# A change to a kernel

A Trainium2 kernel in raw Bass. Each change is traced through the code before it is run; then its result is given, and at the end why.

## The inputs

From the reference program:

~~~python
kernel_name = 'mk_decoder_preln_d1_seqx_r8_6d1da4'
~~~

The reference program's inputs, by name, type and shape:

~~~text
x: float32 [4, 512, 128]
ctx_1024: float32 [4, 77, 128]
mask_BxS2_ik0: int32 [4, 77]
L0_attn_Wq: float32 [128, 128]
L0_attn_bq: float32 [128]
L0_attn_Wk: float32 [128, 128]
L0_attn_bk: float32 [128]
L0_attn_Wv: float32 [128, 128]
L0_attn_bv: float32 [128]
L0_attn_Wo: float32 [128, 128]
L0_attn_bo: float32 [128]
L0_xattn_Wq: float32 [128, 128]
L0_xattn_bq: float32 [128]
L0_xattn_Wk: float32 [128, 128]
L0_xattn_bk: float32 [128]
L0_xattn_Wv: float32 [128, 128]
L0_xattn_bv: float32 [128]
L0_ffn_gate_weight: float32 [8, 128]
L0_ffn_w_gate: float32 [8, 64, 128]
L0_ffn_w_up: float32 [8, 64, 128]
L0_ffn_w_down: float32 [8, 128, 64]
L0_ffn_ws_gate: float32 [128, 128]
L0_ffn_ws_up: float32 [128, 128]
L0_ffn_ws_down: float32 [128, 128]
~~~

## The kernel

This version passes the check below. Parts that the changes do not touch are left out, as marked.

~~~python
import struct
from contextlib import ExitStack
import concourse.bass as bass
from concourse import mybir
ALU = mybir.AluOpType
ACT = mybir.ActivationFunctionType
AX_X = mybir.AxisListType.X
F32 = mybir.dt.float32
BF16 = mybir.dt.bfloat16
I32 = mybir.dt.int32
U32 = mybir.dt.uint32
P = 128
B = 4
# ... lines 14 to 19 left out
FC = 5
# ... lines 21 to 23 left out
KM = 96
KS = ROWX + NPART
KMX = ROWX + NPART
KSX = ROWX + 2 * NPART
SCALE = float(DK) ** -0.5
# ... lines 29 to 34 stand in the diff
PIECES = ([[(g, 0, 0)] for g in range(4)]
          + [[(g, 1, 0), (g, 3, 384)] for g in range(4)]
          + [[(0, 2, 0), (1, 2, 256)], [(2, 2, 0), (3, 2, 256)]])
SETS = [(0, 4), (4, 8), (8, 10)]
GROUPS = [(half, e) for half in range(2) for e in range(2)]
TPG = len(PIECES)
TILES = TPG * len(GROUPS)
POOL_TILES = (0, 5, 9)
def head(half, e, g):
    return 8 * half + 2 * g + e
def on_pool(t):
    return t % TPG in POOL_TILES
def applied_before(t, pool):
    return sum(on_pool(x) == pool for x in range(t + 1))
POOL_N, DVE_N = applied_before(TILES - 1, True), applied_before(TILES - 1, False)
def decoder_layer(nc, x, ctx_in, mask, wq, wk, wv, wo, wxq, wxk, wxv, bias_cols, bias_rows,
                  wg, wu, wd, gate, ident, diag, decay, sel, iota, out):
    x_v = x.rearrange("b (t p) d -> b p t d", p=P)
    out_v = out.rearrange("b (t p) d -> b p t d", p=P)
    ctx = ExitStack()
    with ctx:
# ... lines 56 to 62 stand in the diff
        mask_scr = nc.dram_tensor("mask_scr", (NPART, B, P), BF16, kind="Internal").ap()
        mx_scr = nc.dram_tensor("mx_scr", (NPART * H, N), BF16, kind="Internal").ap()
        mxx_scr = nc.dram_tensor("mxx_scr", (NPART * H, N), BF16, kind="Internal").ap()
        kx_scr = nc.dram_tensor("kx_scr", (NPART, P, NK), BF16, kind="Internal").ap()
        w_sb = sb("w_sb", [P, 7, P])
# ... lines 68 to 70 left out
        wg_sb = sb("wg_sb", [P, FC * P])
        wu_sb = sb("wu_sb", [P, FC * P])
        wd_sb = sb("wd_sb", [P, FC, P])
# ... lines 74 to 85 left out
        mask_i = sb("mask_i", [B, NK], I32)
        mask_s = sb("mask_s", [B, 2, P])
        mask_b = sb("mask_b", [B, NPART, P], BF16)
# ... lines 89 to 110 left out
        at = sb("at", [P, NT, P])
# ... lines 112 to 153 left out
        hm = sb("hm", [P, FC, N])
        yo = sb("yo", [P, NT, P])
        bank = [ctx.enter_context(nc.psum_tensor(f"bank{i}", [P, N], F32)) for i in range(8)]
# ... lines 157 to 159 left out
        c_bank = bank[5:7]
        x_bank = bank[7]
        w_in = sem("w_in")
        mask_in = sem("mask_in")
        set_up = sem("set_up")
# ... lines 165 to 171 stand in the diff
        s_tr = sem("s_tr")
        s_proj = sem("s_proj")
        s_split = sem("s_split")
        scr_out = sem("scr_out")
        stack_in = sem("stack_in")
        max_ready = sem("max_ready")
        mb_free = [sem("mb_free0"), sem("mb_free1")]
        mx_split = sem("mx_split")
        mx_tr = sem("mx_tr")
        max_row = sem("max_row")
        sc_ready = sem("sc_ready")
        exp_done = sem("exp_done")
        dec_dve = sem("dec_dve")
        dec_pool = sem("dec_pool")
        pv_done = sem("pv_done")
# ... lines 187 to 192 stand in the diff
        c_ready = sem("c_ready")
        c_free = [sem("c_free0"), sem("c_free1")]
        x_split = sem("x_split")
        xscr_out = sem("xscr_out")
        xk_in = sem("xk_in")
        xq_in = sem("xq_in")
        xmx_split = sem("xmx_split")
        xmax_row = sem("xmax_row")
        xpv_done = sem("xpv_done")
        xb_ready = sem("xb_ready")
        xb_free = sem("xb_free")
        x_norm = sem("x_norm")
        g_sig = sem("g_sig")
        g_step = sem("g_step")
        tanh_done = sem("tanh_done")
        gate_done = sem("gate_done")
# ... lines 209 to 214 stand in the diff
        def _(sp):
            sp.dma_start(mask_i[:, :], mask).then_inc(mask_in, 16)
            for i, w in enumerate((wq, wk, wv, wo, wxq, wxk, wxv)):
                sp.dma_start(w_sb[:, i, :], w).then_inc(w_in, 16)
            for i in range(4):
# ... lines 220 to 228 left out
            sp.dma_start(dec[:, 2, 256:512], decay[:, 0:256]).then_inc(w_in, 16)
            sp.dma_start(sel_f[:, :, :], sel).then_inc(w_in, 16)
            sp.dma_start(iota_sb[:, :], iota).then_inc(w_in, 16)
            sp.dma_start(gate_sb[:, :], gate).then_inc(w_in, 16)
            sp.dma_start(wd_sb[:, :, :], wd.rearrange("c f h -> f c h")).then_inc(w_in, 16)
# ... lines 234 to 248 stand in the diff
                        sp.dma_start(Qs[row:row + DK, :, :],
                                     q_scr[i].rearrange("(h d) t -> d h t", d=DK)).then_inc(stack_in, 16)
# ... lines 251 to 295 stand in the diff
            sp.dma_start(mask_scr.rearrange("i b k -> b i k"), mask_b[:, :, :]).then_inc(mask_out, 16)
            sp.wait_ge(mask_out, 16)
            with sp.Fori(0, B) as b:
                load_x(b)
                load_ctx(b)
                s_dmas(b)
                s_max_rows(b)
                mask_row(b)
                x_keys(b)
# ... lines 305 to 311 stand in the diff
                pool.memset(stack[0:ROWX, :, :].bitcast(F32), 0.0)
            pool.memset(Vs[:, :, :, :], 0.0)
            pool.memset(Vx[:, :, :], 0.0)
            pool.memset(combT[:, :], 0.0)
            for part in (mx_part, mxx_part, comb_part):
                pool.memset(part[:, :, :, :], 0.0)
            pool.memset(eps_sb[:, :], EPS)
            pool.memset(half_pow[:, :], -0.5).then_inc(preset, 1)
            pool.wait_ge(preset, 1)
            for e in range(2):
                pool.memset(Vs[:, :, e:H:2, 16 + 8 * e:24 + 8 * e], 1.0)
                pool.memset(Vx[:, e:H:2, 16 + 8 * e:24 + 8 * e], 1.0).then_inc(preset, 1)
# ... lines 324 to 347 stand in the diff
                s_norm_step(b)
                decay_tiles(b)
                x_norm_step(b, 0)
                x_norm_step(b, 1)
        @block.scalar
        def _(act):
            act.wait_ge(w_in, 16 * N_W)
# ... lines 355 to 434 stand in the diff
                s_max_row(b)
                s_exps(b)
                s_at(b)
                c_keys(b)
# ... lines 439 to 443 left out
        def _(dve):
# ... lines 445 to 465 left out
            dve.tensor_copy(sel_b[:, :, :], sel_f[:, :, :]).then_inc(set_up, 1)
            def carry(i):
                dve.memset(spare[0:1, i:i + 1], 0.0)
            def norm(src, st, m, r, dst, steps, at, scale_sem, scale_at):
# ... lines 470 to 504 stand in the diff
                    for t in range(NT):
                        last = dve.tensor_tensor(Vs[:, t, e:H:2, DK * e:DK * e + DK], src[:, t], bv, ALU.add)
# ... lines 507 to 545 stand in the diff
                                             v[:, :, DK * e:DK * e + DK].rearrange("p (t g) d -> p t g d", g=4),
                                             d[:, :, e:e + 1].rearrange("p (t g) o -> p t g o", g=4)
                                             .broadcast_to([P, NT, 4, DK]), ALU.mult)
                last.then_inc(free, 1)
# ... lines 550 to 657 stand in the diff
                s_front(b)
                s_max(b)
                s_decay(b)
                s_tail(b)
# ... lines 662 to 665 left out
                routing(b)
                experts(b)
        @block.tensor
        def _(pe):
# ... lines 670 to 701 stand in the diff
                last.then_inc(mx_tr, 1)
# ... lines 703 to 711 stand in the diff
                    last = mm(sc_bank[t % 2][:, c:c + w], Ks[0:KS, h, P * kt:P * kt + P],
                              Qs[0:KS, h, P * kt:N])
                last.then_inc(sc_ready, 1)
# ... lines 715 to 724 stand in the diff
                    w = N - P * kt
                    last = mm(s_bank[32 * g:32 * g + 32, P * kt:N], Vs[:, kt, h, :], Ps[:, i, c:c + w],
                              start=(e == 0 and kt == 0), stop=(e == 1 and kt == 2))
# ... lines 728 to 785 stand in the diff
                            u = 17 + 4 * s + g
                            ps = c_use(b, u)
                            h = head(s // 2, s % 2, g)
# ... lines 789 to 839 stand in the diff
                                  start=c == 0, stop=c == FC - 1)
                last.then_inc(down_done, 1)
            pe.wait_ge(w_in, 16 * N_W)
            pe.wait_ge(mask_in, 48)
            pe.wait_ge(preset, 3)
            pe.wait_ge(set_up, 1)
# ... lines 846 to 852 stand in the diff
                            s_scores(b, TPG * (s // 3) + i)
                    if s:
                        s_values(b, s - 1)
                s_tail(b)
# ... lines 857 to 861 left out
def kernel(**inputs):
# ... lines 863 to 891 left out
    out = nc.dram_tensor("out", (B, N, P), F32, kind="ExternalOutput").ap()
    decoder_layer(nc, out=out, **args)
    return run(nc, [arrays], core_ids=[0]).results[0]["out"]
~~~

## The check

Each version is built for the chip and then run in the instruction-level simulator with its race detector on. The run must end, and the outputs must be finite and agree with the reference within bounds. A version can fail by a data race, a semaphore race, a deadlock, NaN or inf, wrong values, a read of memory that it has not written, or a refusal by the build. The simulator fills memory that was never written with NaN and refuses most reads of bytes that still belong to an earlier tile.

## Change 1, to the kernel above

~~~diff
--- before.py
+++ after.py
@@ -29,6 +29,7 @@
 EPS = 1e-5
 ROUTE = 2.5
 TWO_ONES = struct.unpack("f", struct.pack("I", 0x3F803F80))[0]
+START = 1
 FAR = -1e30
 MAX_TILES = [(qt, h, n) for qt in range(NT) for n in [4 // (qt + 1) if qt < 2 else 1] for h in range(0, H, n)]
 XMAX_TILES = [(qt, h, n) for qt in range(NT) for h, n in ((0, 6), (6, 5), (11, 5))]
@@ -56,7 +57,10 @@
         def sb(name, shape, dt=F32):
             return ctx.enter_context(nc.sbuf_tensor(name, shape, dt))
         def sem(name):
-            return ctx.enter_context(nc.semaphore(name))
+            s = ctx.enter_context(nc.semaphore(name))
+            counted.append(s)
+            return s
+        counted = []
         q_scr = nc.dram_tensor("q_scr", (NPART, P, N), BF16, kind="Internal").ap()
         k_scr = nc.dram_tensor("k_scr", (NPART, P, N), BF16, kind="Internal").ap()
         qx_scr = nc.dram_tensor("qx_scr", (NPART, P, N), BF16, kind="Internal").ap()
@@ -165,7 +169,7 @@
         mask_ready = sem("mask_ready")
         mask_out = sem("mask_out")
         preset = sem("preset")
-        mask_rows = sem("mask_rows")
+        counted.clear()
         x_in = sem("x_in")
         s_ln = sem("s_ln")
         s_rstd = sem("s_rstd")
@@ -187,6 +191,7 @@
         sb_free = sem("sb_free")
         n_tr = sem("n_tr")
         s_norm = sem("s_norm")
+        mask_rows = sem("mask_rows")
         ctx_in_s = sem("ctx_in_s")
         x_ln = sem("x_ln")
         x_rstd = sem("x_rstd")
@@ -209,6 +214,11 @@
         down_done = sem("down_done")
         y_ready = sem("y_ready")
         y_out = sem("y_out")
+        with nc.Block() as start:
+            @start.sync
+            def _(sp):
+                for s in counted:
+                    sp.sem_inc(s, START)
         N_W = 7 + 4 + 3 + 11
         block = ctx.enter_context(nc.Block())
         @block.sync
@@ -234,15 +244,15 @@
             sp.dma_start(wg_sb[:, :], wg).then_inc(mask_in, 16)
             sp.dma_start(wu_sb[:, :], wu).then_inc(mask_in, 16)
             def load_x(b):
-                sp.wait_ge(s_ln, 3 * b)
-                sp.wait_ge(s_rstd, 3 * b)
+                sp.wait_ge(s_ln, START + 3 * b)
+                sp.wait_ge(s_rstd, START + 3 * b)
                 sp.dma_start(xin[:, :, :], x_v[b]).then_inc(x_in, 16)
             def s_dmas(b):
-                sp.wait_ge(sc_ready, TILES * b)
-                sp.wait_ge(s_split, 6 * b + 6)
+                sp.wait_ge(sc_ready, START + TILES * b)
+                sp.wait_ge(s_split, START + 6 * b + 6)
                 sp.dma_start(q_scr.rearrange("i r t -> r i t"), q_part[:, :, :]).then_inc(scr_out, 16)
                 sp.dma_start(k_scr.rearrange("i r t -> r i t"), k_part[:, :, :]).then_inc(scr_out, 16)
-                sp.wait_ge(scr_out, 32 * b + 32)
+                sp.wait_ge(scr_out, START + 32 * b + 32)
                 for i in range(NPART):
                     for r in range(NPART):
                         row = DK * (NPART * i + r)
@@ -251,45 +261,45 @@
                         sp.dma_start(Ks[row:row + DK, :, :],
                                      k_scr[r].rearrange("(h d) t -> d h t", d=DK)).then_inc(stack_in, 16)
             def s_max_rows(b):
-                sp.wait_ge(sb_free, 7 * b + 1)
+                sp.wait_ge(sb_free, START + 7 * b + 1)
                 sp.dma_start(mx_scr, mxT[:, :]).then_inc(max_row, 16)
-                sp.wait_ge(max_row, 32 * b + 16)
+                sp.wait_ge(max_row, START + 32 * b + 16)
                 sp.dma_start(Qs[ROWX:ROWX + NPART, :, :], mx_scr.rearrange("(i h) t -> i h t", h=H)).then_inc(max_row, 16)
             def load_ctx(b):
-                sp.wait_ge(c_ready, 44 * b)
+                sp.wait_ge(c_ready, START + 44 * b)
                 sp.dma_start(cin[:, :], ctx_in[b]).then_inc(ctx_in_s, 16)
             def mask_row(b):
-                sp.wait_ge(xpv_done, 4 * b)
+                sp.wait_ge(xpv_done, START + 4 * b)
                 for i in range(NPART):
                     sp.dma_start(Kx[ROWX + i:ROWX + i + 1, :, :],
                                  mask_scr[i:i + 1, bass.ds(b, 1), :].broadcast_to([1, H, P]))\
                       .then_inc(mask_rows, 16)
             def x_keys(b):
-                sp.wait_ge(x_split, 6 * b + 3)
+                sp.wait_ge(x_split, START + 6 * b + 3)
                 sp.dma_start(kx_scr.rearrange("i r t -> r i t"), kx_part[:, :, :]).then_inc(xscr_out, 16)
-                sp.wait_ge(xscr_out, 32 * b + 16)
+                sp.wait_ge(xscr_out, START + 32 * b + 16)
                 for i in range(NPART):
                     for r in range(NPART):
                         row = DK * (NPART * i + r)
                         sp.dma_start(Kx[row:row + DK, :, 0:NK],
                                      kx_scr[r].rearrange("(h d) t -> d h t", d=DK)).then_inc(xk_in, 16)
             def x_queries(b):
-                sp.wait_ge(x_split, 6 * b + 6)
+                sp.wait_ge(x_split, START + 6 * b + 6)
                 sp.dma_start(qx_scr.rearrange("i r t -> r i t"), qx_part[:, :, :]).then_inc(xscr_out, 16)
-                sp.wait_ge(xscr_out, 32 * b + 32)
+                sp.wait_ge(xscr_out, START + 32 * b + 32)
                 for i in range(NPART):
                     for r in range(NPART):
                         row = DK * (NPART * i + r)
                         sp.dma_start(Qx[row:row + DK, :, :],
                                      qx_scr[i].rearrange("(h d) t -> d h t", d=DK)).then_inc(xq_in, 16)
             def x_max_rows(b):
-                sp.wait_ge(xb_free, 7 * b + 1)
+                sp.wait_ge(xb_free, START + 7 * b + 1)
                 sp.dma_start(mxx_scr, mxxT[:, :]).then_inc(xmax_row, 16)
-                sp.wait_ge(xmax_row, 32 * b + 16)
+                sp.wait_ge(xmax_row, START + 32 * b + 16)
                 sp.dma_start(Qx[ROWX + NPART:ROWX + 2 * NPART, :, :], mxx_scr.rearrange("(i h) t -> i h t", h=H))\
                   .then_inc(xmax_row, 16)
             def store_y(b):
-                sp.wait_ge(y_ready, b + 1)
+                sp.wait_ge(y_ready, START + b + 1)
                 sp.dma_start(out_v[b], yo[:, :, :]).then_inc(y_out, 16)
             sp.wait_ge(preset, 1)
             sp.wait_ge(mask_ready, 6)
@@ -305,7 +315,7 @@
                 x_queries(b)
                 x_max_rows(b)
                 store_y(b)
-            sp.wait_ge(y_out, 16 * B)
+            sp.wait_ge(y_out, START + 16 * B)
         @block.gpsimd
         def _(pool):
             for stack in (Qs, Ks, Qx, Kx):
@@ -324,24 +334,24 @@
             pool.wait_ge(w_in, 16 * N_W)
             pool.wait_ge(preset, 3)
             def s_norm_step(b):
-                pool.wait_ge(s_ln, 3 * b + 2)
+                pool.wait_ge(s_ln, START + 3 * b + 2)
                 pool.tensor_tensor(ve[:, :], mv[:, :, 1], eps_sb[:, :], ALU.add).then_inc(s_rstd, 1)
-                pool.wait_ge(s_rstd, 3 * b + 1)
+                pool.wait_ge(s_rstd, START + 3 * b + 1)
                 pool.tensor_tensor(rstd[:, :], ve[:, :], half_pow[:, :], ALU.pow).then_inc(s_rstd, 1)
-                pool.wait_ge(x_in, 16 * b + 16)
-                pool.wait_ge(sb_free, 7 * b)
+                pool.wait_ge(x_in, START + 16 * b + 16)
+                pool.wait_ge(sb_free, START + 7 * b)
                 pool.tensor_tensor(xb[:, :, :], xin[:, :, :], brow[:, 1:2, :].broadcast_to([P, NT, P]),
                                    ALU.add).then_inc(s_rstd, 1)
             def x_norm_step(b, k):
-                pool.wait_ge(x_ln, 6 * b + 3 * k + 2)
+                pool.wait_ge(x_ln, START + 6 * b + 3 * k + 2)
                 pool.tensor_tensor(vex[:, :], mvx[:, :, 1], eps_sb[:, :], ALU.add).then_inc(x_rstd, 1)
-                pool.wait_ge(x_rstd, 4 * b + 2 * k + 1)
+                pool.wait_ge(x_rstd, START + 4 * b + 2 * k + 1)
                 pool.tensor_tensor(rstdx[:, :], vex[:, :], half_pow[:, :], ALU.pow).then_inc(x_rstd, 1)
             def decay_tiles(b):
                 for t in range(TILES):
                     if on_pool(t):
                         kind = 0 if t % TPG < 4 else 1 if t % TPG < 8 else 2
-                        pool.wait_ge(exp_done, TILES * b + t + 1)
+                        pool.wait_ge(exp_done, START + TILES * b + t + 1)
                         pool.tensor_tensor(Ps[:, t % TPG, :], Ps[:, t % TPG, :], dec[:, kind, :],
                                            ALU.mult).then_inc(dec_pool, 1)
             with pool.Fori(0, B) as b:
@@ -355,80 +365,80 @@
             def copy(dst, src, signal):
                 act.activation(dst, src, ACT.Copy).then_inc(signal, 1)
             def s_front(b):
-                act.wait_ge(s_tr, b + 1)
-                act.wait_ge(s_proj, 3 * b)
+                act.wait_ge(s_tr, START + b + 1)
+                act.wait_ge(s_proj, START + 3 * b)
                 copy(xnT[:, :], mx_bank[0][:, :], mb_free[0])
                 for i, part in ((0, q_part), (1, k_part)):
-                    act.wait_ge(s_proj, 3 * b + 1 + i)
-                    act.wait_ge(scr_out, 32 * b)
-                    act.wait_ge(s_split, 6 * b)
+                    act.wait_ge(s_proj, START + 3 * b + 1 + i)
+                    act.wait_ge(scr_out, START + 32 * b)
+                    act.wait_ge(s_split, START + 6 * b)
                     ps = mx_bank[1 - i]
                     act.activation(qk_f[:, i, :], ps[:, :], ACT.Identity, bias=bcol[:, i:i + 1])
                     act.activation(part[:, 0, :], ps[:, :], ACT.Identity, bias=bcol[:, i:i + 1])\
                        .then_inc(mb_free[1 - i], 1)
             def s_max_row(b):
-                act.wait_ge(mx_tr, b + 1)
-                act.wait_ge(max_row, 32 * b)
+                act.wait_ge(mx_tr, START + b + 1)
+                act.wait_ge(max_row, START + 32 * b)
                 copy(mxT[:, :], s_bank[0:NPART * H, 0:N // 2].bitcast(BF16), sb_free)
             def s_exps(b):
                 for t in range(TILES):
                     s = 3 * (t // TPG) + (0 if t % TPG < 4 else 1 if t % TPG < 8 else 2)
-                    act.wait_ge(sc_ready, TILES * b + t + 1)
-                    act.wait_ge(pv_done, 12 * b + max(s - 2, 0))
+                    act.wait_ge(sc_ready, START + TILES * b + t + 1)
+                    act.wait_ge(pv_done, START + 12 * b + max(s - 2, 0))
                     act.activation(Ps[:, t % TPG, :], sc_bank[t % 2][:, :], ACT.Exp, scale=SCALE)\
                        .then_inc(exp_done, 1)
                     if t == TILES // 2 + 3:
                         s_out(b, 0)
                 s_out(b, 1)
             def s_out(b, half):
-                act.wait_ge(pv_done, 12 * b + 6 * half + 6)
-                act.wait_ge(n_tr, 4 * b)
+                act.wait_ge(pv_done, START + 12 * b + 6 * half + 6)
+                act.wait_ge(n_tr, START + 4 * b)
                 copy(Nh[:, half, :], s_bank[:, :], sb_free)
             def s_at(b):
-                act.wait_ge(n_tr, 4 * b + 3)
+                act.wait_ge(n_tr, START + 4 * b + 3)
                 copy(atT[:, :], s_bank[:, :], sb_free)
             def c_keys(b):
-                act.wait_ge(c_ready, 44 * b + 1)
+                act.wait_ge(c_ready, START + 44 * b + 1)
                 copy(cT[:, :], c_bank[0][:, 0:NK], c_free[0])
-                act.wait_ge(c_ready, 44 * b + 2)
-                act.wait_ge(xscr_out, 32 * b)
+                act.wait_ge(c_ready, START + 44 * b + 2)
+                act.wait_ge(xscr_out, START + 32 * b)
                 act.activation(kx_f[:, :], c_bank[1][:, 0:NK], ACT.Identity, bias=bcol[:, 3:4])
                 act.activation(kx_part[:, 0, :], c_bank[1][:, 0:NK], ACT.Identity, bias=bcol[:, 3:4])\
                    .then_inc(c_free[1], 1)
             def c_front(b):
-                act.wait_ge(c_ready, 44 * b + 4)
+                act.wait_ge(c_ready, START + 44 * b + 4)
                 copy(xn2T[:, :], c_bank[1][:, :], c_free[1])
-                act.wait_ge(c_ready, 44 * b + 5)
+                act.wait_ge(c_ready, START + 44 * b + 5)
                 act.activation(qx_f[:, :], c_bank[0][:, :], ACT.Identity, bias=bcol[:, 2:3])
                 act.activation(qx_part[:, 0, :], c_bank[0][:, :], ACT.Identity, bias=bcol[:, 2:3])\
                    .then_inc(c_free[0], 1)
             def c_max_row(b):
-                act.wait_ge(xb_ready, 9 * b + 1)
-                act.wait_ge(xmax_row, 32 * b)
+                act.wait_ge(xb_ready, START + 9 * b + 1)
+                act.wait_ge(xmax_row, START + 32 * b)
                 copy(mxxT[:, :], x_bank[0:NPART * H, 0:N // 2].bitcast(BF16), xb_free)
             def c_exps(b):
                 for t in range(H):
                     u = 17 + t
-                    act.wait_ge(c_ready, 44 * b + u + 1)
-                    act.wait_ge(xpv_done, 4 * b + max(t // 4 - 1, 0))
+                    act.wait_ge(c_ready, START + 44 * b + u + 1)
+                    act.wait_ge(xpv_done, START + 4 * b + max(t // 4 - 1, 0))
                     act.activation(Px[:, t % 8, :], c_bank[u % 2][:, :], ACT.Exp, scale=SCALE)\
                        .then_inc(c_free[u % 2], 1)
                     if t in (11, 15):
                         c_out(b, t // 15)
             def c_out(b, half):
-                act.wait_ge(xpv_done, 4 * b + 2 * half + 2)
+                act.wait_ge(xpv_done, START + 4 * b + 2 * half + 2)
                 copy(Nx[:, half, :], x_bank[:, :], xb_free)
             def experts(b):
-                act.wait_ge(c_ready, 44 * b + 34)
+                act.wait_ge(c_ready, START + 44 * b + 34)
                 copy(xn2T[:, :], c_bank[1][:, :], c_free[1])
-                act.wait_ge(xb_ready, 9 * b + 4)
+                act.wait_ge(xb_ready, START + 9 * b + 4)
                 act.activation(eg[:, :, :], x_bank[:, 0:NT * E].rearrange("p (t e) -> p t e", e=E),
                                ACT.Exp, scale=-1.0).then_inc(xb_free, 1)
-                act.wait_ge(xb_ready, 9 * b + 5)
+                act.wait_ge(xb_ready, START + 9 * b + 5)
                 copy(combT[0:NPART * E, :], x_bank[0:NPART * E, 0:N // 2].bitcast(BF16), xb_free)
                 for c in range(FC):
-                    act.wait_ge(c_ready, 44 * b + 35 + 2 * c)
-                    act.wait_ge(gate_done, 14 * b + (3 * (c - 2) + 1 if c >= 2 else 0))
+                    act.wait_ge(c_ready, START + 44 * b + 35 + 2 * c)
+                    act.wait_ge(gate_done, START + 14 * b + (3 * (c - 2) + 1 if c >= 2 else 0))
                     act.activation(th[:, c % 2, :], c_bank[0][:, :], ACT.Tanh, scale=0.5).then_inc(tanh_done, 1)
             with act.Fori(0, B) as b:
                 s_front(b)
@@ -470,35 +480,35 @@
                 for t in range(NT):
                     last = dve.bn_stats(st[:, t, :], src[:, t, :])
                 last.then_inc(steps, 1)
-                dve.wait_ge(steps, at + 1)
+                dve.wait_ge(steps, START + at + 1)
                 carry(0)
                 for t in range(NT):
                     last = dve.bn_aggr(m[:, t, :], st[:, t, :])
                 last.then_inc(steps, 1)
-                dve.wait_ge(steps, at + 2)
-                dve.wait_ge(scale_sem, scale_at)
+                dve.wait_ge(steps, START + at + 2)
+                dve.wait_ge(scale_sem, START + scale_at)
                 for t in range(NT):
                     last = dve.tensor_scalar(dst[:, t, :], src[:, t, :], m[:, t, 0:1], r[:, t:t + 1],
                                              ALU.subtract, ALU.mult)
                 last.then_inc(steps, 1)
             def s_front(b):
-                dve.wait_ge(x_in, 16 * b + 16)
-                dve.wait_ge(s_tr, b)
+                dve.wait_ge(x_in, START + 16 * b + 16)
+                dve.wait_ge(s_tr, START + b)
                 norm(xin, stats, mv, rstd, xn, s_ln, 3 * b, s_rstd, 3 * b + 2)
-                dve.wait_ge(scr_out, 32 * b)
+                dve.wait_ge(scr_out, START + 32 * b)
                 for i, part in ((0, q_part), (1, k_part)):
-                    dve.wait_ge(mb_free[1 - i], 24 * b + 1 + i)
+                    dve.wait_ge(mb_free[1 - i], START + 24 * b + 1 + i)
                     dve.tensor_tensor(qk_r[:, i, :], qk_f[:, i, :], part[:, 0, :], ALU.subtract)\
                        .then_inc(s_split, 1)
                 for i, part in ((0, q_part), (1, k_part)):
-                    dve.wait_ge(s_split, 6 * b + 1 + i)
+                    dve.wait_ge(s_split, START + 6 * b + 1 + i)
                     dve.tensor_copy(part[:, 1, :], qk_r[:, i, :]).then_inc(s_split, 1)
                 for i, part in ((0, q_part), (1, k_part)):
-                    dve.wait_ge(s_split, 6 * b + 3 + i)
+                    dve.wait_ge(s_split, START + 6 * b + 3 + i)
                     dve.tensor_tensor(part[:, 2, :], qk_r[:, i, :], part[:, 1, :], ALU.subtract)\
                        .then_inc(s_split, 1)
-                dve.wait_ge(s_proj, 3 * b + 3)
-                dve.wait_ge(pv_done, 12 * b)
+                dve.wait_ge(s_proj, START + 3 * b + 3)
+                dve.wait_ge(pv_done, START + 12 * b)
                 for e in range(2):
                     src = mx_bank[1][:, :].rearrange("p (t g e d) -> p t g e d", t=NT, e=2, d=DK)[:, :, :, e, :]
                     bv = brow[:, 0, :].rearrange("p (g e d) -> p g e d", e=2, d=DK)[:, :, e, :]
@@ -507,39 +517,39 @@
                 last.then_inc(mb_free[1], 1)
             def s_max(b):
                 for n, (qt, h, k) in enumerate(MAX_TILES):
-                    dve.wait_ge(max_ready, len(MAX_TILES) * b + n + 1)
+                    dve.wait_ge(max_ready, START + len(MAX_TILES) * b + n + 1)
                     if n == 0:
-                        dve.wait_ge(mx_split, 4 * b)
+                        dve.wait_ge(mx_split, START + 4 * b)
                     w = P * (qt + 1)
                     dve.tensor_reduce(mx[:, qt, h:h + k],
                                       mx_bank[n % 2][:, 0:k * w].rearrange("p (h k) -> p h k", k=w),
                                       axis=AX_X, op=ALU.max, negate=True).then_inc(mb_free[n % 2], 1)
-                dve.wait_ge(mb_free[0], 24 * b + 24)
-                dve.wait_ge(mb_free[1], 24 * b + 24)
-                dve.wait_ge(mx_tr, b)
+                dve.wait_ge(mb_free[0], START + 24 * b + 24)
+                dve.wait_ge(mb_free[1], START + 24 * b + 24)
+                dve.wait_ge(mx_tr, START + b)
                 split(mx, mx_r, mx_part, mx_split, 4 * b)
             def split(src, rest, part, steps, at):
                 dve.tensor_copy(part[:, :, 0, :], src[:, :, :]).then_inc(steps, 1)
-                dve.wait_ge(steps, at + 1)
+                dve.wait_ge(steps, START + at + 1)
                 dve.tensor_tensor(rest[:, :, :], src[:, :, :], part[:, :, 0, :], ALU.subtract).then_inc(steps, 1)
-                dve.wait_ge(steps, at + 2)
+                dve.wait_ge(steps, START + at + 2)
                 dve.tensor_copy(part[:, :, 1, :], rest[:, :, :]).then_inc(steps, 1)
-                dve.wait_ge(steps, at + 3)
+                dve.wait_ge(steps, START + at + 3)
                 dve.tensor_tensor(part[:, :, 2, :], rest[:, :, :], part[:, :, 1, :], ALU.subtract)\
                    .then_inc(steps, 1)
             def s_decay(b):
                 for t in range(TILES):
                     if not on_pool(t):
                         kind = 0 if t % TPG < 4 else 1 if t % TPG < 8 else 2
-                        dve.wait_ge(exp_done, TILES * b + t + 1)
+                        dve.wait_ge(exp_done, START + TILES * b + t + 1)
                         dve.tensor_tensor(Ps[:, t % TPG, :], Ps[:, t % TPG, :], dec[:, kind, :],
                                           ALU.mult).then_inc(dec_dve, 1)
             def normalise(b, half, ps, d, dst, ready, ready_at, steps, steps_at, free):
                 v = ps[:, :].rearrange("p (u c) -> p u c", c=32)
-                dve.wait_ge(ready, ready_at)
-                dve.wait_ge(steps, steps_at)
+                dve.wait_ge(ready, START + ready_at)
+                dve.wait_ge(steps, START + steps_at)
                 dve.reciprocal(d[:, :, :], v[:, :, 16:32:8]).then_inc(steps, 1)
-                dve.wait_ge(steps, steps_at + 1)
+                dve.wait_ge(steps, START + steps_at + 1)
                 for e in range(2):
                     to = dst[:, :, 64 * half:64 * half + 64].rearrange("p t (g c) -> p t g c", g=4)
                     last = dve.tensor_tensor(to[:, :, :, DK * e:DK * e + DK],
@@ -550,108 +560,108 @@
             def s_tail(b):
                 for half in range(2):
                     if half:
-                        dve.wait_ge(sb_free, 7 * b + 4)
+                        dve.wait_ge(sb_free, START + 7 * b + 4)
                     normalise(b, half, s_bank, den, at, n_tr, 4 * b + 1 + half, s_norm, 2 * b + half, sb_free)
-                dve.wait_ge(n_tr, 4 * b + 4)
-                dve.wait_ge(s_rstd, 3 * b + 3)
-                dve.wait_ge(x_norm, 3 * b)
+                dve.wait_ge(n_tr, START + 4 * b + 4)
+                dve.wait_ge(s_rstd, START + 3 * b + 3)
+                dve.wait_ge(x_norm, START + 3 * b)
                 dve.tensor_tensor(x1[:, :, :], s_bank[:, :].rearrange("p (t d) -> p t d", d=P),
                                   xb[:, :, :], ALU.add).then_inc(sb_free, 1)
             def c_keys(b):
-                dve.wait_ge(c_free[1], 17 * b + 1)
+                dve.wait_ge(c_free[1], START + 17 * b + 1)
                 dve.tensor_tensor(kx_r[:, :], kx_f[:, :], kx_part[:, 0, :], ALU.subtract).then_inc(x_split, 1)
-                dve.wait_ge(x_split, 6 * b + 1)
+                dve.wait_ge(x_split, START + 6 * b + 1)
                 dve.tensor_copy(kx_part[:, 1, :], kx_r[:, :]).then_inc(x_split, 1)
-                dve.wait_ge(x_split, 6 * b + 2)
+                dve.wait_ge(x_split, START + 6 * b + 2)
                 dve.tensor_tensor(kx_part[:, 2, :], kx_r[:, :], kx_part[:, 1, :], ALU.subtract)\
                    .then_inc(x_split, 1)
-                dve.wait_ge(c_ready, 44 * b + 3)
-                dve.wait_ge(xpv_done, 4 * b)
+                dve.wait_ge(c_ready, START + 44 * b + 3)
+                dve.wait_ge(xpv_done, START + 4 * b)
                 for e in range(2):
                     src = c_bank[0][0:NK, 0:P].rearrange("p (g e d) -> p g e d", e=2, d=DK)[:, :, e, :]
                     bv = brow[0:NK, 2, :].rearrange("p (g e d) -> p g e d", e=2, d=DK)[:, :, e, :]
                     last = dve.tensor_tensor(Vx[0:NK, e:H:2, DK * e:DK * e + DK], src, bv, ALU.add)
                 last.then_inc(c_free[0], 1)
             def c_front(b):
-                dve.wait_ge(sb_free, 7 * b + 7)
+                dve.wait_ge(sb_free, START + 7 * b + 7)
                 norm(x1, statsx, mvx, rstdx, xn2, x_ln, 6 * b, x_rstd, 4 * b + 2)
-                dve.wait_ge(c_free[0], 17 * b + 3)
+                dve.wait_ge(c_free[0], START + 17 * b + 3)
                 dve.tensor_tensor(qx_r[:, :], qx_f[:, :], qx_part[:, 0, :], ALU.subtract).then_inc(x_split, 1)
-                dve.wait_ge(x_split, 6 * b + 4)
+                dve.wait_ge(x_split, START + 6 * b + 4)
                 dve.tensor_copy(qx_part[:, 1, :], qx_r[:, :]).then_inc(x_split, 1)
-                dve.wait_ge(x_split, 6 * b + 5)
+                dve.wait_ge(x_split, START + 6 * b + 5)
                 dve.tensor_tensor(qx_part[:, 2, :], qx_r[:, :], qx_part[:, 1, :], ALU.subtract)\
                    .then_inc(x_split, 1)
             def c_max(b):
                 for n, (qt, h, k) in enumerate(XMAX_TILES):
                     u = 5 + n
-                    dve.wait_ge(c_ready, 44 * b + u + 1)
+                    dve.wait_ge(c_ready, START + 44 * b + u + 1)
                     dve.tensor_reduce(mxx[:, qt, h:h + k],
                                       c_bank[u % 2][:, 0:k * NK].rearrange("p (h k) -> p h k", k=NK),
                                       axis=AX_X, op=ALU.max, negate=True).then_inc(c_free[u % 2], 1)
-                dve.wait_ge(c_free[0], 17 * b + 9)
-                dve.wait_ge(c_free[1], 17 * b + 8)
+                dve.wait_ge(c_free[0], START + 17 * b + 9)
+                dve.wait_ge(c_free[1], START + 17 * b + 8)
                 split(mxx, mxx_r, mxx_part, xmx_split, 4 * b)
             def c_tail(b):
                 for half in range(2):
                     if half:
-                        dve.wait_ge(xb_free, 7 * b + 4)
+                        dve.wait_ge(xb_free, START + 7 * b + 4)
                     normalise(b, half, x_bank, denx, atx, xb_ready, 9 * b + 2 + half, x_norm,
                               3 * b + half, xb_free)
-                dve.wait_ge(xb_free, 7 * b + 5)
+                dve.wait_ge(xb_free, START + 7 * b + 5)
                 dve.tensor_tensor(x2[:, :, :], x1[:, :, :], atx[:, :, :], ALU.add).then_inc(x_norm, 1)
-                dve.wait_ge(x_norm, 3 * b + 3)
+                dve.wait_ge(x_norm, START + 3 * b + 3)
                 norm(x2, statsx, mvx, rstdx, xn2, x_ln, 6 * b + 3, x_rstd, 4 * b + 4)
             def routing(b):
                 at = 12 * b
-                dve.wait_ge(xb_free, 7 * b + 6)
+                dve.wait_ge(xb_free, START + 7 * b + 6)
                 dve.tensor_scalar(sg[:, :, :], eg[:, :, :], 1.0, None, ALU.add).then_inc(g_step, 1)
-                dve.wait_ge(g_step, at + 1)
+                dve.wait_ge(g_step, START + at + 1)
                 dve.reciprocal(eg[:, :, :], sg[:, :, :]).then_inc(g_step, 1)
-                dve.wait_ge(g_step, at + 2)
+                dve.wait_ge(g_step, START + at + 2)
                 carry(1)
                 for t in range(NT):
                     last = dve.max(top[:, t, :], eg[:, t, :])
                 last.then_inc(g_step, 1)
-                dve.wait_ge(g_step, at + 3)
+                dve.wait_ge(g_step, START + at + 3)
                 carry(2)
                 for t in range(NT):
                     last = dve.max_index(topi[:, t, :], top[:, t, :], eg[:, t, :])
                 dve.scalar_tensor_tensor(wsum[:, :, :], top[:, :, 0:1], 1e-20, top[:, :, 1:2], ALU.add, ALU.add)\
                    .then_inc(g_step, 1)
-                dve.wait_ge(g_step, at + 4)
+                dve.wait_ge(g_step, START + at + 4)
                 dve.tensor_copy(topf[:, :, :], topi[:, :, 0:2])
                 dve.reciprocal(wsum[:, :, :], wsum[:, :, :]).then_inc(g_step, 1)
-                dve.wait_ge(g_step, at + 5)
+                dve.wait_ge(g_step, START + at + 5)
                 dve.scalar_tensor_tensor(topw[:, :, :], top[:, :, 0:2], ROUTE, wsum[:, :, :].broadcast_to([P, NT, 2]),
                                          ALU.mult, ALU.mult).then_inc(g_step, 1)
-                dve.wait_ge(g_step, at + 6)
+                dve.wait_ge(g_step, START + at + 6)
                 for k in range(2):
                     for t in range(NT):
                         last = dve.tensor_scalar(comb[:, k, t, :], iota_sb[:, :], topf[:, t, k:k + 1],
                                                  topw[:, t, k:k + 1], ALU.is_equal, ALU.mult)
                 last.then_inc(g_step, 1)
-                dve.wait_ge(g_step, at + 7)
+                dve.wait_ge(g_step, START + at + 7)
                 dve.tensor_tensor(comb_f[:, :, :], comb[:, 0], comb[:, 1], ALU.add).then_inc(g_step, 1)
-                dve.wait_ge(g_step, at + 8)
+                dve.wait_ge(g_step, START + at + 8)
                 split(comb_f, comb_r, comb_part, g_step, at + 8)
             def experts(b):
                 for c in range(FC):
                     n = 14 * b + 3 * c
-                    dve.wait_ge(tanh_done, FC * b + c + 1)
+                    dve.wait_ge(tanh_done, START + FC * b + c + 1)
                     dve.scalar_tensor_tensor(ga[:, c % 2, :], th[:, c % 2, :], 1.0, c_bank[0][:, :],
                                              ALU.add, ALU.mult).then_inc(gate_done, 1)
-                    dve.wait_ge(c_ready, 44 * b + 36 + 2 * c)
-                    dve.wait_ge(gate_done, n + 1)
+                    dve.wait_ge(c_ready, START + 44 * b + 36 + 2 * c)
+                    dve.wait_ge(gate_done, START + n + 1)
                     dve.scalar_tensor_tensor(hm[:, c, :], ga[:, c % 2, :], 0.5, c_bank[1][:, :],
                                              ALU.mult, ALU.mult).then_inc(gate_done, 1)
                     if c < FC - 1:
-                        dve.wait_ge(xb_ready, 9 * b + 6 + c)
-                        dve.wait_ge(gate_done, n + 2)
+                        dve.wait_ge(xb_ready, START + 9 * b + 6 + c)
+                        dve.wait_ge(gate_done, START + n + 2)
                         dve.tensor_tensor(hm[:, c, :], hm[:, c, :], x_bank[:, :], ALU.mult)\
                            .then_inc(gate_done, 1)
-                dve.wait_ge(down_done, b + 1)
-                dve.wait_ge(y_out, 16 * b)
+                dve.wait_ge(down_done, START + b + 1)
+                dve.wait_ge(y_out, START + 16 * b)
                 dve.tensor_tensor(yo[:, :, :], x_bank[:, :].rearrange("p (t d) -> p t d", d=P), x2[:, :, :],
                                   ALU.add).then_inc(y_ready, 1)
             with dve.Fori(0, B) as b:
@@ -670,32 +680,32 @@
             def mm(dst, lhsT, rhs, start=True, stop=True):
                 return pe.matmul(dst, lhsT, rhs, start=start, stop=stop, skip_group_check=True)
             def s_front(b):
-                pe.wait_ge(s_ln, 3 * b + 3)
-                pe.wait_ge(mb_free[0], 24 * b)
+                pe.wait_ge(s_ln, START + 3 * b + 3)
+                pe.wait_ge(mb_free[0], START + 24 * b)
                 for t in range(NT):
                     last = pe.transpose(mx_bank[0][:, P * t:P * t + P], xn[:, t, :], id_f[:, :])
                 last.then_inc(s_tr, 1)
-                pe.wait_ge(mb_free[0], 24 * b + 1)
-                pe.wait_ge(mb_free[1], 24 * b)
+                pe.wait_ge(mb_free[0], START + 24 * b + 1)
+                pe.wait_ge(mb_free[1], START + 24 * b)
                 mm(mx_bank[1][:, :], w_sb[:, WQ, :], xnT[:, :]).then_inc(s_proj, 1)
                 mm(mx_bank[0][:, :], w_sb[:, WK, :], xnT[:, :]).then_inc(s_proj, 1)
-                pe.wait_ge(mb_free[1], 24 * b + 1)
+                pe.wait_ge(mb_free[1], START + 24 * b + 1)
                 for t in range(NT):
                     last = mm(mx_bank[1][:, P * t:P * t + P], xnT[:, P * t:P * t + P], w_sb[:, WV, :])
                 last.then_inc(s_proj, 1)
             def s_max(b):
-                pe.wait_ge(stack_in, 288 * b + 288)
+                pe.wait_ge(stack_in, START + 288 * b + 288)
                 for n, (qt, h0, k) in enumerate(MAX_TILES):
                     w = P * (qt + 1)
-                    pe.wait_ge(mb_free[n % 2], 24 * b + 2 + n // 2)
+                    pe.wait_ge(mb_free[n % 2], START + 24 * b + 2 + n // 2)
                     for i in range(k):
                         mm(mx_bank[n % 2][:, w * i:w * i + w], Qs[0:KM, h0 + i, P * qt:P * qt + P],
                            Ks[0:KM, h0 + i, 0:w], stop=False)
                         last = mm(mx_bank[n % 2][:, w * i + w - P:w * i + w], id_b[:, :], diag_b[:, :],
                                   start=False)
                     last.then_inc(max_ready, 1)
-                pe.wait_ge(mx_split, 4 * b + 4)
-                pe.wait_ge(sb_free, 7 * b)
+                pe.wait_ge(mx_split, START + 4 * b + 4)
+                pe.wait_ge(sb_free, START + 7 * b)
                 for t in range(NT):
                     last = pe.transpose(s_bank[:, P // 2 * t:P // 2 * (t + 1)].bitcast(BF16),
                                         mx_part[:, t].rearrange("p i h -> p (i h)"), id_b[:, :])
@@ -703,9 +713,9 @@
             def s_scores(b, t):
                 half, e = GROUPS[t // TPG]
                 if t >= 2:
-                    pe.wait_ge(exp_done, TILES * b + t - 1)
+                    pe.wait_ge(exp_done, START + TILES * b + t - 1)
                 else:
-                    pe.wait_ge(exp_done, TILES * b)
+                    pe.wait_ge(exp_done, START + TILES * b)
                 for g, kt, c in PIECES[t % TPG]:
                     h = head(half, e, g)
                     w = N - P * kt
@@ -715,10 +725,10 @@
             def s_values(b, s):
                 half, e = GROUPS[s // 3]
                 if s % 6 == 0:
-                    pe.wait_ge(sb_free, 7 * b + 1 + s // 6)
+                    pe.wait_ge(sb_free, START + 7 * b + 1 + s // 6)
                 t1 = TPG * (s // 3) + SETS[s % 3][1] - 1
-                pe.wait_ge(dec_dve, DVE_N * b + applied_before(t1, False))
-                pe.wait_ge(dec_pool, POOL_N * b + applied_before(t1, True))
+                pe.wait_ge(dec_dve, START + DVE_N * b + applied_before(t1, False))
+                pe.wait_ge(dec_pool, START + POOL_N * b + applied_before(t1, True))
                 pieces = [(i, *piece) for i in range(*SETS[s % 3]) for piece in PIECES[i]]
                 for i, g, kt, c in sorted(pieces, key=lambda p: (p[2], p[1])):
                     h = head(half, e, g)
@@ -728,58 +738,58 @@
                 last.then_inc(pv_done, 1)
             def s_tail(b):
                 for half in range(2):
-                    pe.wait_ge(sb_free, 7 * b + 3 + half)
+                    pe.wait_ge(sb_free, START + 7 * b + 3 + half)
                     for t in range(NT):
                         last = pe.transpose(s_bank[:, P * t:P * t + P], Nh[:, half, P * t:P * t + P], id_f[:, :])
                     last.then_inc(n_tr, 1)
-                pe.wait_ge(sb_free, 7 * b + 5)
+                pe.wait_ge(sb_free, START + 7 * b + 5)
                 for t in range(NT):
                     last = pe.transpose(s_bank[:, P * t:P * t + P], at[:, t, :], id_f[:, :])
                 last.then_inc(n_tr, 1)
-                pe.wait_ge(sb_free, 7 * b + 6)
+                pe.wait_ge(sb_free, START + 7 * b + 6)
                 for t in range(NT):
                     last = mm(s_bank[:, P * t:P * t + P], atT[:, P * t:P * t + P], w_sb[:, WO, :])
                 last.then_inc(n_tr, 1)
             def c_use(b, u):
-                pe.wait_ge(c_free[u % 2], 17 * b + u // 2)
+                pe.wait_ge(c_free[u % 2], START + 17 * b + u // 2)
                 return c_bank[u % 2]
             def c_keys(b):
-                pe.wait_ge(gate_done, 14 * b)
+                pe.wait_ge(gate_done, START + 14 * b)
                 ps = c_use(b, 0)
-                pe.wait_ge(ctx_in_s, 16 * b + 16)
+                pe.wait_ge(ctx_in_s, START + 16 * b + 16)
                 pe.transpose(ps[:, 0:NK], cin[:, :], id_f[0:NK, 0:NK]).then_inc(c_ready, 1)
-                pe.wait_ge(c_free[0], 17 * b + 1)
+                pe.wait_ge(c_free[0], START + 17 * b + 1)
                 ps = c_use(b, 1)
                 mm(ps[:, 0:NK], w_sb[:, WXK, :], cT[:, :]).then_inc(c_ready, 1)
                 ps = c_use(b, 2)
                 mm(ps[0:NK, 0:P], cT[:, :], w_sb[:, WXV, :]).then_inc(c_ready, 1)
             def c_front(b):
-                pe.wait_ge(x_ln, 6 * b + 3)
+                pe.wait_ge(x_ln, START + 6 * b + 3)
                 ps = c_use(b, 3)
                 for t in range(NT):
                     last = pe.transpose(ps[:, P * t:P * t + P], xn2[:, t, :], id_f[:, :])
                 last.then_inc(c_ready, 1)
-                pe.wait_ge(c_free[1], 17 * b + 2)
+                pe.wait_ge(c_free[1], START + 17 * b + 2)
                 ps = c_use(b, 4)
                 mm(ps[:, :], w_sb[:, WXQ, :], xn2T[:, :]).then_inc(c_ready, 1)
             def c_max(b):
-                pe.wait_ge(xk_in, 144 * b + 144)
-                pe.wait_ge(mask_rows, 48 * b + 48)
-                pe.wait_ge(xq_in, 144 * b + 144)
+                pe.wait_ge(xk_in, START + 144 * b + 144)
+                pe.wait_ge(mask_rows, START + 48 * b + 48)
+                pe.wait_ge(xq_in, START + 144 * b + 144)
                 for n, (qt, h0, k) in enumerate(XMAX_TILES):
                     ps = c_use(b, 5 + n)
                     for i in range(k):
                         last = mm(ps[:, NK * i:NK * i + NK], Qx[0:KMX, h0 + i, P * qt:P * qt + P],
                                   Kx[0:KMX, h0 + i, 0:NK])
                     last.then_inc(c_ready, 1)
-                pe.wait_ge(xmx_split, 4 * b + 4)
-                pe.wait_ge(y_ready, b)
+                pe.wait_ge(xmx_split, START + 4 * b + 4)
+                pe.wait_ge(y_ready, START + b)
                 for t in range(NT):
                     last = pe.transpose(x_bank[:, P // 2 * t:P // 2 * (t + 1)].bitcast(BF16),
                                         mxx_part[:, t].rearrange("p i h -> p (i h)"), id_b[:, :])
                 last.then_inc(xb_ready, 1)
             def c_attend(b):
-                pe.wait_ge(xmax_row, 32 * b + 32)
+                pe.wait_ge(xmax_row, START + 32 * b + 32)
                 for s in range(5):
                     if s < 4:
                         for g in range(4):
@@ -789,51 +799,51 @@
                             mm(ps[:, :], Kx[0:KSX, h, :], Qx[0:KSX, h, :]).then_inc(c_ready, 1)
                     if s:
                         v = s - 1
-                        pe.wait_ge(c_free[0], 17 * b + 11 + 2 * v)
-                        pe.wait_ge(c_free[1], 17 * b + 10 + 2 * v)
+                        pe.wait_ge(c_free[0], START + 17 * b + 11 + 2 * v)
+                        pe.wait_ge(c_free[1], START + 17 * b + 10 + 2 * v)
                         if v % 2 == 0:
-                            pe.wait_ge(xb_free, 7 * b + 1 + v // 2)
+                            pe.wait_ge(xb_free, START + 7 * b + 1 + v // 2)
                         for g in range(4):
                             last = mm(x_bank[32 * g:32 * g + 32, :], Vx[:, head(v // 2, v % 2, g), :],
                                       Px[:, 4 * (v % 2) + g, :], start=v % 2 == 0, stop=v % 2 == 1)
                         last.then_inc(xpv_done, 1)
                 for half in range(2):
-                    pe.wait_ge(xb_free, 7 * b + 3 + half)
+                    pe.wait_ge(xb_free, START + 7 * b + 3 + half)
                     for t in range(NT):
                         last = pe.transpose(x_bank[:, P * t:P * t + P], Nx[:, half, P * t:P * t + P], id_f[:, :])
                     last.then_inc(xb_ready, 1)
             def experts(b):
-                pe.wait_ge(x_ln, 6 * b + 6)
+                pe.wait_ge(x_ln, START + 6 * b + 6)
                 ps = c_use(b, 33)
                 for t in range(NT):
                     last = pe.transpose(ps[:, P * t:P * t + P], xn2[:, t, :], id_f[:, :])
                 last.then_inc(c_ready, 1)
-                pe.wait_ge(c_free[1], 17 * b + 17)
-                pe.wait_ge(xb_free, 7 * b + 5)
+                pe.wait_ge(c_free[1], START + 17 * b + 17)
+                pe.wait_ge(xb_free, START + 7 * b + 5)
                 for t in range(NT):
                     last = mm(x_bank[:, E * t:E * t + E], xn2T[:, P * t:P * t + P], gate_sb[:, :])
                 last.then_inc(xb_ready, 1)
                 for c in range(FC):
                     for k, w in enumerate((wg_sb, wu_sb)):
                         if c:
-                            pe.wait_ge(gate_done, 14 * b + 3 * (c - 1) + 1 + k)
+                            pe.wait_ge(gate_done, START + 14 * b + 3 * (c - 1) + 1 + k)
                         else:
-                            pe.wait_ge(c_free[k], 17 * b + 17)
+                            pe.wait_ge(c_free[k], START + 17 * b + 17)
                         mm(c_bank[k][:, :], w[:, P * c:P * c + P], xn2T[:, :]).then_inc(c_ready, 1)
                     if c == 0:
-                        pe.wait_ge(g_step, 12 * b + 12)
-                        pe.wait_ge(xb_free, 7 * b + 6)
+                        pe.wait_ge(g_step, START + 12 * b + 12)
+                        pe.wait_ge(xb_free, START + 7 * b + 6)
                         for t in range(NT):
                             last = pe.transpose(x_bank[:, P // 2 * t:P // 2 * (t + 1)].bitcast(BF16),
                                                 comb_part[:, t].rearrange("p i e -> p (i e)"), id_b[:, :])
                         last.then_inc(xb_ready, 1)
                     if c < FC - 1:
                         if c:
-                            pe.wait_ge(gate_done, 14 * b + 3 * c)
+                            pe.wait_ge(gate_done, START + 14 * b + 3 * c)
                         else:
-                            pe.wait_ge(xb_free, 7 * b + 7)
+                            pe.wait_ge(xb_free, START + 7 * b + 7)
                         mm(x_bank[:, :], sel_b[:, c, :], combT[:, :]).then_inc(xb_ready, 1)
-                pe.wait_ge(gate_done, 14 * b + 14)
+                pe.wait_ge(gate_done, START + 14 * b + 14)
                 for t in range(NT):
                     for c in range(FC):
                         last = mm(x_bank[:, P * t:P * t + P], hm[:, c, P * t:P * t + P], wd_sb[:, c, :],
@@ -846,7 +856,7 @@
             with pe.Fori(0, B) as b:
                 s_front(b)
                 s_max(b)
-                pe.wait_ge(max_row, 32 * b + 32)
+                pe.wait_ge(max_row, START + 32 * b + 32)
                 for s in range(13):
                     if s < 12:
                         for i in range(*SETS[s % 3]):
~~~

### Trace

1. Hunks in order.
- Line 29 adds `START = 1`.
- Line 56: `sem` also appends to a list `counted`; `counted = []` follows the function.
- Line 165: `counted.clear()` replaces the `mask_rows` creation. Line 187 creates `mask_rows` later.
- Line 209: a first `nc.Block()` whose sync part runs `sp.sem_inc(s, START)` for every entry of `counted`.
- SP hunks: every wait of the loop body and the last `y_out` wait gain `START +`.
- Pool, Act, DVE and PE hunks: the same on their waits, and inside the helpers `norm`, `split`, `normalise`, `c_use`.
- No tensor, bank, shape or data instruction changes.

2. Name order. `counted = []` stands after `def sem` but before the first `sem(...)` call at `w_in`, so the closure finds it. Names created before the clear: w_in, mask_in, set_up, mask_ready, mask_out, preset. Those stay at zero. Everything from `x_in` to `y_out` is raised by one, and the pairs `mb_free` and `c_free` are made through `sem`, so each member is included. Is `mask_rows` in the list? It is now created after `n_tr` and `s_norm`, past the clear, so yes.

3. Are the six uncounted semaphores still waited at old values? `sp.wait_ge(preset, 1)`, `sp.wait_ge(mask_ready, 6)`, `sp.wait_ge(mask_out, 16)`, `pool.wait_ge(w_in, 16 * N_W)`, `pe.wait_ge(mask_in, 48)`, `pe.wait_ge(preset, 3)`, `pe.wait_ge(set_up, 1)` are unshifted. They match the split.

4. Is any counted wait left without the shift, so that it releases one early? SP: s_ln, s_rstd, sc_ready, s_split, scr_out, sb_free, max_row, c_ready, xpv_done, x_split, xscr_out, xb_free, xmax_row, y_ready, y_out all carry it. Pool: s_ln, s_rstd, x_in, sb_free, x_ln, x_rstd, exp_done carry it. PE: the free-standing `pe.wait_ge(max_row, START + 32 * b + 32)` carries it, as do s_scores, s_values, c_attend and experts. Act and DVE hunks show no bare wait on a counted name. Lines left out are marked as untouched; the setup lines of DVE precede the loop and cannot be inspected.

5. Is any wait shifted twice, which would hang? `norm` adds START to `at + 1`, `at + 2` and `scale_at`; its callers still pass `3 * b`, `3 * b + 2`, `6 * b`, `4 * b + 2`. `split` receives `4 * b` and, in routing, `at + 8` with `at = 12 * b`, both raw. `normalise` receives `4 * b + 1 + half` and `2 * b + half` raw. Each is shifted once.

6. Values by hand. b=0: `load_x` waits s_ln ≥ 1 and meets the start value; x_in then goes 1 to 17. DVE waits 16·0+16+1 = 17, met only by the full DMA. s_ln goes 1, 2, 3, 4; Pool waits 3, PE waits 4. Middle trip b=2: stack_in wait is 576+288+1 = 865; start 1 plus three trips of 18 DMAs at 16 gives 865. Last trip b=3: c_free[0] wait 51+17+1 = 69, against 1 + 17·4 = 69. The end wait is y_out ≥ 65 = 1 + 4·16. mask_rows at b=3 waits 144+48+1 = 193 = 1 + 4·48. The counts are the old ones plus one on both sides.

7. Can the start increments race with the waits or the DMA increments? If another engine entered the main block before SP finished, DVE's own step on s_ln would still come after its wait on x_in, whose DMA SP issues after the increments. The increments stand in their own `with nc.Block() as start`, which closes before `block = ctx.enter_context(nc.Block())` opens. SP itself is in order, so its DMA issues follow. For the other engines the order follows from their waits on `w_in`, whose DMAs SP issues after the increments, and also from the end of a block if that joins all engines. The printed code leans on that by using a separate block at all. The Trainium skill does not say how a block ends; this place remains a residual risk.

8. DMA semaphores now get a +1 from SP and then +16 steps: x_in, scr_out, stack_in, max_row, ctx_in_s, xscr_out, xk_in, xq_in, xmax_row, mask_rows, y_out. The Trainium skill's DMA page asks that such a semaphore be dedicated, be 0 at first DMA use, and be awaited at multiples of 16. Here it is 1 and waits are 16k+1. Does this let a wait pass early? By the same page the sixteen increments sum to 16, so 17 is reached only after all land; a value of 16 no longer satisfies the shifted wait. The arithmetic is sound, but the stated rule is broken, and a checker that enforces it would object. That is a possible refusal or semaphore complaint, not a traced failure.

9. Waits met by several writers: sb_free and mb_free are raised by Act and DVE in a chain the waits impose. Adding a constant before the chain leaves each threshold at the same increment as before, provided step 7 holds.

10. Expression form: `START + 3 * b` places an int left of a loop expression, where the old code wrote `3 * b + 1`. The old code already multiplies with the int on the left, so reflected operators are in use; addition in that form is not shown elsewhere in printed lines. The risk is small.

11. Memory order. Since every threshold maps to the same producer, each data read keeps its old ordering edge: Qs before `s_max`, mxT before its store, Kx rows before `c_max`. `mask_row` still waits xpv_done ≥ 4b+1 before overwriting Kx. No new bytes are touched, and `sem_inc` has no memory operand.

12. Weighing. No count is off, none is doubled, and the moved `mask_rows` is covered. The riskiest new access is the SP `sem_inc` on semaphores that DMAs raise and other engines await; what closes it is the separate `start` block ending before the main block, with every threshold raised by the same amount. Remaining doubt: a check on mixed DMA semaphores, which would show as a refusal or a semaphore race. The forecast is a pass.

Verdict before the run: it passes the check (chance of passing: 69 in 100).

### Result

The version passed the check.

## Why change 1 passed

A near version deadlocked:

~~~text
DeadlockException: Deadlock detected!
simulate(): machine quiescent with 18 timeline(s) still parked — deadlock:
  core 0 I-1338: parked on SemWait { wait: SyncWait { sync_type: semaphore, id: 132, ant_name: Some("c_ready"), wait_mode: sem_ge_reg, wait_value: None, wait_reg: Some("DVE_tmp_973") }, receive_overhead_ns: 7 }
  core 0 I-2248: parked on SemWait { wait: SyncWait { sync_type: semaphore, id: 106, ant_name: Some("mask_rows"), wait_mode: sem_ge_reg, wait_value: None, wait_reg: Some("PE_tmp_2244") }, receive_overhead_ns: 12 }
[cut]
~~~

From that version to this one:

~~~diff
--- before.py
+++ after.py
@@ -170,5 +170,4 @@
         mask_out = sem("mask_out")
         preset = sem("preset")
-        mask_rows = sem("mask_rows")
         counted.clear()
         x_in = sem("x_in")
@@ -193,4 +192,5 @@
         n_tr = sem("n_tr")
         s_norm = sem("s_norm")
+        mask_rows = sem("mask_rows")
         ctx_in_s = sem("ctx_in_s")
         x_ln = sem("x_ln")
~~~

The shift works only if every semaphore awaited at `START + ...` is in `counted`, because only those get `sp.sem_inc(s, START)`. That rule comes from the code. The easiest slip is a semaphore created before `counted.clear()` but awaited inside the loop. Here `mask_rows = sem("mask_rows")` stands after `s_norm`, past the clear. It starts at 1, gains 3 × 16 = 48 per trip, and meets `pe.wait_ge(mask_rows, START + 48 * b + 48)` at 49 on the first trip.

The near version created it just before the clear. Its count then reaches 48 after the first trip's three DMAs, one short of 49. The message shows the wait on `mask_rows` parked with register `PE_tmp_2244`. The DVE wait on `c_ready` is likely downstream: PE's `c_max` raises `c_ready` only after the mask wait. The rest of the message is cut.

The increments sit in their own `with nc.Block() as start`, closed before the main block opens. The DMA page of the Trainium skill says a DMA's semaphore must be 0 at first use; these start at 1, and the simulator's pass settles nothing about that on a chip (not run).

The trace in hindsight. Step 2 decided it: `mask_rows` is created past the clear, so it is raised by one. Step 6 confirmed the value, 193 = 1 + 4·48 on the last trip. The result settles step 8's doubt about a checker objecting to a DMA semaphore that starts at 1, and step 10's about an int to the left of a loop expression: this build and simulator accepted both. Step 7's order between blocks rested in part on a reading of `nc.Block()` that no printed line states; the run found no race there. Step 4 could not see the left-out DVE setup lines.

To carry over. When semaphores gain a start value through a list filled at creation, check for each one that its place relative to the list's clear agrees with whether its waits carry the offset.
